# Decoder layer: causal attention, cross-attention and a 4-bit gated feed-forward

A Trainium2 kernel in raw Bass, and a series of changes to it. Each change is traced through the code, then its result is given.

The kernel keeps the residual `xacc` of eight blocks in SBUF and runs causal self-attention over groups of four heads: `LAST` groups in a `Fori` loop, then the last group unrolled. A group is a software pipeline of ten slots, in which PE, ACT, Vector and Pool each issue their share of scores, softmax, transposes, value products and output projection. The last group also runs cross-attention and the third normalisation, trailing by a few slots and ending in a tail of slots 10 to 13, while the first feed-forward weights are unpacked, scaled and split. Most operands are split into a high and a low part, so that three matmul passes give the product. All ordering is by hand-written semaphore counts, some of them started at `PRIME`; each PSUM bank and each two-deep SBUF buffer is reused only after a wait that covers its last reader.

## The inputs

The reference program's inputs, by name, type and shape:

~~~text
x: float32 [8, 128, 512]
ctx_4096: float32 [8, 128, 512]
L0_attn_w_q: float32 [512, 4096]
L0_attn_w_k: float32 [512, 1024]
L0_attn_w_v: float32 [512, 1024]
L0_attn_w_o: float32 [4096, 512]
L0_ffn_gate_qweight: int32 [64, 1376]
L0_ffn_gate_scales: float16 [4, 1376]
L0_ffn_gate_zeros: int32 [4, 172]
L0_ffn_up_qweight: int32 [64, 1376]
L0_ffn_up_scales: float16 [4, 1376]
L0_ffn_up_zeros: int32 [4, 172]
L0_ffn_down_qweight: int32 [172, 512]
L0_ffn_down_scales: float16 [11, 512]
L0_ffn_down_zeros: int32 [11, 64]
~~~

## The kernel

This version passes the check below. Parts that the changes do not touch are left out, as marked.

~~~python
from contextlib import ExitStack
import concourse.bass as bass
from concourse import mybir
ALU = mybir.AluOpType
ACT = mybir.ActivationFunctionType
AX_X = mybir.AxisListType.X
F32 = mybir.dt.float32
F32R = mybir.dt.float32r
F16 = mybir.dt.float16
I32 = mybir.dt.int32
P = 128
EPS = 1e-5
MASKED = -1e30
NIBBLES = 8
PRIME = 2
def decoder_kernel(nc, x, ctx_in, w_q, w_k, w_v, w_o,
                   gate_q, gate_s, gate_z, up_q, up_s, up_z, down_q, down_s, down_z, out):
    NB, S, H = x.shape
    T = NB * S
    HC = H // P
    NG = w_k.shape[1] // P
    HG = w_q.shape[1] // w_k.shape[1]
    HALF = 512
    NH = T // HALF
    BH = HALF // S
    INTER = gate_q.shape[1]
    NT = (INTER + P - 1) // P
    SCALE = float(P) ** -0.5
    assert S == P and H == HALF and NH == 2 and HG == 4 and NG % 2 == 0
    HBLK = ["k", "v"] + [f"q{j}" for j in range(HG)]
    BLOCKS = [(u, 1) for u in HBLK] + [(u, 0) for u in HBLK]
    NBLK = len(BLOCKS)
    FILL = {0: [0, 1], 1: [2, 3], 2: [4], 3: [5], 4: [6], 5: [7], 6: [8], 7: [9], 8: [10], 9: [11]}
    TURN_V = {1: 1, 6: 0}
    CTX_FILL = {t: (2 * (t - 2), 2 * (t - 2) + 1) for t in range(2, 2 + NB // 2)}
    SLOTS = NB + 2
    AT_NORM2, AT_SIM, AT_NORM3 = 3, 4, 6
    ALL_SLOTS = NB + AT_NORM3
    EARLY = 4
    EARLY_TILES = 2
    EARLY_UNPACK = {1: 0, 2: 1, 3: 2, 4: 3}
    EARLY_SCALE = {2: 0, 3: 1, 5: 2, 6: 3}
    EARLY_SECOND = {4: 0, 5: 1, 6: 2, 7: 3}
    SPLIT = {0: ["o0", "o1"], 1: ["o2", "o3"], 2: ["k"], 3: ["v"], 4: ["q0"], 5: ["q1"], 6: ["q2"], 7: ["q3"]}
    FIRST_UNITS = len(HBLK)
    UNITS = len(HBLK) + HG
    with ExitStack() as stack:
        def sem(name):
            return stack.enter_context(nc.semaphore(name))
        def allocator(scope):
            return lambda name, shape, dt=F32: scope.enter_context(nc.sbuf_tensor(name, shape, dt))
        sb = allocator(stack)
        xacc = sb("xacc", [P, NB, H])
        xn = sb("xn", [P, 2, H])
        ident = sb("ident", [P, P])
        causal = sb("causal", [P, P])
# ... lines 57 to 60 left out
        halfneg = sb("halfneg", [P, 1])
        xm = sb("xm", [P, 2, H])
        f_q = sb("f_q", [P, 2, 2, HC, P], I32)
        f_z = sb("f_z", [P, 2, 2, HC, P // NIBBLES], I32)
# ... lines 65 to 81 left out
        psum = stack.enter_context(nc.psum_tensor("psum", [P, 8, HALF], F32))
        BK_S, BK_T, BK_PV, BK_O, BK_VT, BK_PROJ = 0, 2, 4, 6, 1, (3, 5)
        BK_XT, BK_XS, BK_XC, BK_FT = BK_VT, 7, 3, 5
        CTX_BANK = [BK_XS] * 4 + [BK_FT] * 4
        def gate_up_bank(r, m, h):
            return 4 * r + 2 * m + h
# ... lines 88 to 192 left out
        FIRST_BLOCKS = len(HBLK)
        CTX_BLOCKS = NG * NBLK
        LAST = NG - 1
        ATT = NG * NB
        TILES = NB
        def weight(unit, raw=False):
            kind, j = unit[0], int(unit[1:] or 0)
            if raw:
                return {"k": lambda: wk_raw[:], "v": lambda: wv_raw[:],
# ... lines 202 to 204 left out
        def width(n):
            return min(P, INTER - n * P)
        block = stack.enter_context(nc.Block())
        @block.sync
        def _(sp):
# ... lines 210 to 253 left out
            for g in range(NG):
                before = g * UNITS + (0 if g == 0 else HG)
                if g + 1 < NG:
                    sp.wait_ge(w_lo, before + 1)
# ... lines 258 to 268 left out
            for c in range(NT):
                done = 2 * (NT - 1) if c == 0 else 2 * NT + c - 1
                sp.wait_ge(fm_ready, done)
                sp.wait_ge(fw_ready, done)
# ... lines 273 to 278 left out
        def _(pe):
            for s in (score_done, pt_done, pv_done, o_done, gu_done):
                pe.sem_inc(s, PRIME)
            def passes(dst, a_hi, a_lo, b_hi, b_lo, start, stop):
                pe.matmul(dst, a_hi, b_hi, start=start, stop=False)
                pe.matmul(dst, a_hi, b_lo, start=False, stop=False)
                return pe.matmul(dst, a_lo, b_hi, start=False, stop=stop)
            def turn_tile(bank, src):
                for c in range(HC):
                    mm = pe.transpose(psum[:, bank, c * P:(c + 1) * P], src[:, c * P:(c + 1) * P], ident[:])
                return mm
# ... lines 290 to 296 left out
            def turn_v():
                for k in range(BH):
                    mm = pe.transpose(psum[:, BK_VT, k * P:(k + 1) * P], vt[:, k * P:(k + 1) * P], ident[:])
                mm.then_inc(vt_done, 1)
# ... lines 301 to 316 left out
            for i in range(NB - BH, FIRST_BLOCKS):
                pe.wait_ge(w_lo, i + 1)
                pe.wait_ge(proj_out, i - 1)
                project(HBLK[i], 0, BK_PROJ[i % 2])
            def out_heads(g, u):
                step = g * NB
                pe.wait_ge(atlo_ready, step + u + 1 + PRIME)
                pe.wait_ge(w_lo, g * UNITS + FIRST_UNITS + HG)
                pe.wait_ge(o_added, step + u + PRIME)
                for j in range(HG):
                    mm = passes(psum[:, BK_O, :], at_hi[:, u % 2, j, :], at_lo[:, u % 2, j, :],
                                wo_hi[:, j, :], wo_lo[:, j, :], j == 0, j == HG - 1)
                mm.then_inc(o_done, 1)
            def turn_context(t, k):
                if t in CTX_FILL:
                    b = CTX_FILL[t][k]
                    if b == 0:
                        pe.wait_ge(ld_cx, 16)
                    elif CTX_BANK[b] == CTX_BANK[b - 1]:
                        pe.wait_ge(cx_out, b)
                    else:
                        pe.wait_ge(proj_out, CTX_BLOCKS)
                    turn_tile(CTX_BANK[b], cx[:, b, :]).then_inc(cx_turned, 1)
            def cross_scores(t):
                b = t - AT_SIM
                if 0 <= b < NB:
                    pe.wait_ge(ln_hi[1], b + 1)
                    pe.wait_ge(cx_out, max(b + 1, CTX_BANK.index(BK_FT)))
                    if b >= 1:
                        pe.wait_ge(xs_exp, b)
                    for c in range(HC):
                        mm = pe.matmul(psum[:, BK_XS, 0:P], query_t[:, b % 2, c, :],
                                       cxt[:, c, b * P:(b + 1) * P], start=(c == 0), stop=(c == HC - 1))
                    mm.then_inc(xs_done, 1)
            def turn_queries(t):
                b = t - AT_NORM2
                if 0 <= b < NB:
                    pe.wait_ge(ln_ready[1], b + 1)
                    if b >= 1:
                        pe.wait_ge(ln_hi[1], b)
                    else:
                        pe.wait_ge(vt_lo, NG * NH)
                    turn_tile(BK_XT, xn[:, b % 2, :]).then_inc(ln_turned[1], 1)
            def cross_output(t):
                b = t - AT_SIM
                if 0 <= b < NB:
                    pe.wait_ge(xs_prob, b + 1)
                    if b == 0:
                        pe.wait_ge(proj_out, CTX_BLOCKS)
                    else:
                        pe.wait_ge(x_added, b)
                    pe.matmul(psum[:, BK_XC, :], xprobs[:, b % 2, :], cx[:, b, :],
                              start=True, stop=True).then_inc(xc_done, 1)
            def turn_third(t):
                b = t - AT_NORM3
                if 0 <= b < NB:
                    pe.wait_ge(ln_ready[2], b + 1)
                    if b >= 1:
                        pe.wait_ge(ln_lo[2], b)
                    else:
                        pe.wait_ge(cx_out, NB)
                    turn_tile(BK_FT, xm[:, b % 2, :]).then_inc(ln_turned[2], 1)
            def group(g, more):
                step, blocks = g * NB, g * NBLK + FIRST_BLOCKS
                for t in range(SLOTS):
                    if t < NB:
                        pe.wait_ge(masked, step + t + PRIME)
                        pe.wait_ge(proj_out, blocks + (0 if t < BH else len(HBLK)))
                        for j in range(HG):
                            mm = pe.matmul(psum[:, BK_S, j * P:(j + 1) * P],
                                           qt[:, j, t * P:(t + 1) * P], kt[:, t * P:(t + 1) * P],
                                           start=True, stop=True)
                        mm.then_inc(score_done, 1)
                    if 1 <= t <= NB:
                        u = t - 1
                        pe.wait_ge(prob_ready, step + u + 1)
                        pe.wait_ge(ptlo_ready, step + u + PRIME)
                        for j in range(HG):
                            mm = pe.transpose(psum[:, BK_T, j * P:(j + 1) * P], probs[:, u % 2, j, :], ident[:])
                        mm.then_inc(pt_done, 1)
                    if t in TURN_V and (more or TURN_V[t] == 1):
                        n = TURN_V[t]
                        i = BLOCKS.index(("v", n))
                        pe.wait_ge(proj_out, blocks + i + 1)
                        pe.wait_ge(vt_lo, g * NH + (2 - n))
                        turn_v()
                    if not more:
                        turn_context(t, 0)
                    for i in FILL[t]:
                        unit, n = BLOCKS[i]
                        if n == 0 and not more:
                            continue
                        k = HBLK.index(unit)
                        pe.wait_ge(w_lo, g * UNITS + (k + 1 if n == 1 else FIRST_UNITS + HG + k + 1))
                        pe.wait_ge(proj_out, blocks + i - 1)
                        project(unit, n, BK_PROJ[i % 2])
                    if not more:
                        cross_scores(t)
                        if t >= EARLY:
                            out_heads(g, t - 2)
                        turn_queries(t)
                    if 1 <= t <= NB:
                        u = t - 1
                        pe.wait_ge(ptlo_ready, step + u + 1 + PRIME)
                        pe.wait_ge(vt_lo, g * NH + (1 if u < BH else 2))
                        pe.wait_ge(atlo_ready, step + u + PRIME)
                        passes(psum[:, BK_PV, :], v_hi[:, u, :], v_lo[:, u, :],
                               pt_hi[:].rearrange("p a b -> p (a b)"), pt_lo[:].rearrange("p a b -> p (a b)"),
                               True, True).then_inc(pv_done, 1)
                    if not more:
                        turn_context(t, 1)
                        cross_output(t)
                        turn_third(t)
                    if t >= 2 and (more or t < EARLY):
                        out_heads(g, t - 2)
            with pe.Fori(0, LAST) as g:
                group(g, True)
            group(LAST, False)
            def gate_up(n, r, w, m, h):
                pe.wait_ge(flo_ready, n * 2 + m + 1)
                for c in range(HC):
                    cols = slice(h * HALF, (h + 1) * HALF)
                    mm = passes(psum[0:w, gate_up_bank(r, m, h), :], f_hi[:, r, m, c, 0:w],
                                f_lo[:, r, m, c, 0:w], ft_hi[:, c, cols], ft_lo[:, c, cols],
                                c == 0, c == HC - 1)
                if h == NH - 1:
                    mm.then_inc(gu_done, 1)
            def inner_tile(n, r, w):
                pe.wait_ge(int_ready, n + PRIME - 1)
                for m in range(2):
                    for h in range(NH):
                        gate_up(n, r, w, m, h)
            for t in range(SLOTS, ALL_SLOTS):
                cross_scores(t)
                turn_queries(t)
                k = t - SLOTS
                if k == 0:
                    pe.wait_ge(ln_lo[2], BH)
                    pe.wait_ge(o_added, ATT + PRIME)
                if k < EARLY_TILES * 2:
                    gate_up(k // 2, k // 2, P, k % 2, 0)
                cross_output(t)
                turn_third(t)
            pe.wait_ge(ln_lo[2], NB)
            for n in range(EARLY_TILES):
                for m in range(2):
                    gate_up(n, n, P, m, 1)
            with pe.Fori(0, (NT - 3 - EARLY_TILES) // 2) as pair:
                for r in range(2):
                    inner_tile(pair * 2 + EARLY_TILES + r, r, P)
            for n in range(NT - 3, NT):
                inner_tile(n, n % 2, width(n))
            last_r = (NT - 1) % 2
            free_last = [gate_up_bank(last_r, m, h) for h in range(NH) for m in range(2)]
            free_first = [b for b in range(NB) if b not in free_last]
            for c in range(NT):
                w, r, m = width(c), (NT + c) % 2, (c // 2) % 2
                pe.wait_ge(flo_ready, 2 * NT + c + 1)
                pe.wait_ge(intlo_ready, c + 1 + PRIME)
                for b in free_first + free_last if c == 0 else range(NB):
                    if c == 0 and b == free_first[0]:
                        pe.wait_ge(int_ready, NT - 1 + PRIME)
                    if c == 0 and b == free_last[0]:
                        pe.wait_ge(int_ready, NT + PRIME)
                    mm = passes(psum[:, b, :], int_hi[0:w, c, b * P:(b + 1) * P], int_lo[0:w, c, b * P:(b + 1) * P],
# ... lines 482 to 488 left out
        def _(act):
            def split_first(unit):
                act.copy(weight(unit)[0], weight(unit, raw=True)).then_inc(w_hi, 1)
            def tile_first(b, k, hi, bank):
                act.wait_ge(ln_turned[k], b + 1)
                act.copy(hi[:, :, b * P:(b + 1) * P],
                         psum[:, bank, :].rearrange("p (c t) -> p c t", c=HC)).then_inc(ln_hi[k], 1)
            def project_out(unit, n, bank):
                cols = slice(n * HALF, (n + 1) * HALF)
                dst = vt[:] if unit == "v" else kt[:, cols] if unit == "k" else qt[:, int(unit[1:]), cols]
                act.copy(dst, psum[:, bank, :]).then_inc(proj_out, 1)
            def v_first(n):
                act.copy(v_hi[:, n * BH:(n + 1) * BH, :],
                         psum[:, BK_VT, :].rearrange("p (a b) -> p a b", a=BH)).then_inc(vt_hi, 1)
            def first_unit(i):
                act.wait_ge(ld_w[HBLK[i][0]], 16)
                split_first(HBLK[i])
            def normalise(b, k, dst):
                act.wait_ge(rstd_ready[k], b + 1)
                if b >= 2:
                    act.wait_ge(ln_turned[k], b - 1)
                act.activation(dst[:, b % 2, :], xacc[:, b, :], ACT.Identity, bias=shift[:, b:b + 1],
                               scale=rstd[:, b:b + 1]).then_inc(ln_ready[k], 1)
            for i in range(NB + 1):
                if i < NB:
                    normalise(i, 0, xn)
                if i >= 1:
                    tile_first(i - 1, 0, xt_hi, (BK_T, BK_VT)[(i - 1) % 2])
# ... lines 517 to 528 left out
            def context_first(t, k):
                if t in CTX_FILL:
                    b = CTX_FILL[t][k]
                    act.wait_ge(cx_turned, b + 1)
                    act.copy(cxt[:, :, b * P:(b + 1) * P],
                             psum[:, CTX_BANK[b], :].rearrange("p (c t) -> p c t", c=HC)).then_inc(cx_out, 1)
            def cross_exp(t):
                b = t - AT_SIM
                if 0 <= b < NB:
                    act.wait_ge(xs_neg, b + 1)
                    if b >= 2:
                        act.wait_ge(xc_done, b - 1)
                    act.activation(xprobs[:, b % 2, :], psum[:, BK_XS, 0:P], ACT.Exp,
                                   bias=xneg[:, b % 2:b % 2 + 1], scale=SCALE,
                                   accum_out=xsum[:, b % 2:b % 2 + 1]).then_inc(xs_exp, 1)
                b = t - AT_NORM2
                if 0 <= b < NB:
                    normalise(b, 1, xn)
            def queries_out(t):
                b = t - AT_NORM2
                if 0 <= b < NB:
                    act.wait_ge(ln_turned[1], b + 1)
                    if b >= 2:
                        act.wait_ge(xs_done, b - 1)
                    act.copy(query_t[:, b % 2], psum[:, BK_XT, :].rearrange("p (c t) -> p c t", c=HC)
                             ).then_inc(ln_hi[1], 1)
            def third(t):
                b = t - AT_NORM3
                if 0 <= b < NB:
                    normalise(b, 2, xm)
                    tile_first(b, 2, ft_hi, BK_FT)
            def early_first(unit):
                act.wait_ge(fw_ready, unit + 1)
                act.wait_ge(proj_done, CTX_BLOCKS)
                act.copy(f_hi[:, unit // 2, unit % 2], f_w[:, unit % 2]).then_inc(fhi_ready, 1)
            def group(g, more):
                step, blocks = g * NB, g * NBLK + FIRST_BLOCKS
                for t in range(SLOTS):
                    if 1 <= t <= NB:
                        u = t - 1
                        act.wait_ge(pt_done, step + u + 1 + PRIME)
                        act.wait_ge(pv_done, step + u + PRIME)
                        act.copy(pt_hi[:], psum[:, BK_T, :].rearrange("p (a b) -> p a b", a=HG)
                                 ).then_inc(pthi_ready, 1)
                    if t < NB:
                        act.wait_ge(neg_ready, step + t + 1)
                        for j in range(HG):
                            e = act.activation(probs[:, t % 2, j, :], probs[:, t % 2, j, :], ACT.Exp,
                                               bias=negmax[:, t % 2, j:j + 1], scale=SCALE,
                                               accum_out=rowsum[:, t % 2, j:j + 1])
                        e.then_inc(exp_done, 1)
                    if t in TURN_V and (more or TURN_V[t] == 1):
                        n = TURN_V[t]
                        act.wait_ge(vt_done, g * NH + (3 - n))
                        act.wait_ge(pv_done, step + (0 if n == 1 else BH) + PRIME)
                        v_first(n)
                    if not more:
                        context_first(t, 0)
                    for i in FILL[t]:
                        unit, n = BLOCKS[i]
                        if n == 0 and not more:
                            continue
                        act.wait_ge(proj_done, blocks + i + 1)
                        if unit == "v":
                            act.wait_ge(vt_done, g * NH + (2 - n))
                        else:
                            act.wait_ge(score_done, step + (0 if n == 1 else BH) + PRIME)
                        project_out(unit, n, BK_PROJ[i % 2])
                    if not more:
                        cross_exp(t)
                        queries_out(t)
                    if 1 <= t <= NB:
                        u = t - 1
                        act.wait_ge(pv_done, step + u + 1 + PRIME)
                        act.wait_ge(o_done, step + u - 1 + PRIME)
                        act.copy(at_hi[:, u % 2], psum[:, BK_PV, :].rearrange("p (a b) -> p a b", a=HG)
                                 ).then_inc(athi_ready, 1)
                    if not more:
                        context_first(t, 1)
                        third(t)
                        if t in EARLY_SECOND:
                            early_first(EARLY_SECOND[t])
                    for unit in SPLIT.get(t, ()):
                        if unit[0] == "o":
                            if unit == "o0":
                                act.wait_ge(ld_w["o"], g * 16 + 16)
                                act.wait_ge(o_done, step + PRIME)
                            split_first(unit)
                        elif more:
                            act.wait_ge(ld_w[unit[0]], g * 16 + 32)
                            act.wait_ge(proj_done, blocks + BLOCKS.index((unit, 1)) + 1)
                            split_first(unit)
            with act.Fori(0, LAST) as g:
                group(g, True)
            group(LAST, False)
            for t in range(SLOTS, ALL_SLOTS):
                cross_exp(t)
                queries_out(t)
                third(t)
            def weight_first(unit, r, m, before, w):
                act.wait_ge(fw_ready, unit + 1)
                act.wait_ge(gu_done, before + PRIME)
                act.copy(f_hi[:, r, m, :, 0:w], f_w[:, m, :, 0:w]).then_inc(fhi_ready, 1)
            def tile_weights(n, r, w):
                for m in range(2):
                    weight_first(n * 2 + m, r, m, n * 2 + m - 3, w)
            def down_weights(c):
                w, r, m = width(c), (NT + c) % 2, (c // 2) % 2
                act.wait_ge(fw_ready, 2 * NT + c + 1)
                act.wait_ge(gu_done, (2 * (NT - 2 + c % 2) + m + 1 if c < 4 else 2 * NT + c - 3) + PRIME)
                act.copy(f_hi[0:w, r, m], f_w[0:w, c % 2]).then_inc(fhi_ready, 1)
            def inner(n, r, w):
                act.wait_ge(gu_done, n * 2 + 1 + PRIME)
                act.wait_ge(int_ready, n + PRIME)
                gate = psum[0:w, 4 * r:4 * r + 2, :].rearrange("p a b -> p (a b)")
                act.activation(f_sig[0:w, :], gate, ACT.Sigmoid).then_inc(sig_ready, 1)
            def inner_first(n, w):
                act.wait_ge(int_ready, n + 1 + PRIME)
                act.copy(int_hi[0:w, bass.ds(n, 1), :].rearrange("p a b -> p (a b)"),
                         f_int[0:w, :]).then_inc(inthi_ready, 1)
            inner(0, 0, P)
            tile_weights(2, 0, P)
            inner_first(0, P)
            inner(1, 1, P)
            inner_first(1, P)
            with act.Fori(0, (NT - 3 - EARLY_TILES) // 2) as pair:
                for r in range(2):
                    n = pair * 2 + EARLY_TILES + r
                    inner(n, r, P)
                    tile_weights(n + 1, 1 - r, P)
                    inner_first(n, P)
            for n in range(NT - 3, NT):
                inner(n, n % 2, width(n))
                if n + 1 < NT:
                    tile_weights(n + 1, (n + 1) % 2, width(n + 1))
                else:
                    down_weights(0)
                inner_first(n, width(n))
# ... lines 667 to 674 left out
        def _(pool):
# ... lines 676 to 688 left out
            def after(ins):
                steps[0] += 1
                ins.then_inc(rstd_step, 1)
                pool.wait_ge(rstd_step, steps[0])
            def inverse_deviation(b, k):
                v, r, n = vareps[:, b:b + 1], rstd[:, b:b + 1], newton[:, b:b + 1]
                pool.wait_ge(var_ready[k], b + 1)
                after(pool.tensor_scalar(v, meanvar[:, b, 1:2], EPS, 1.0, ALU.add, ALU.mult))
                after(pool.tensor_tensor(r, v, halfneg[:], ALU.pow))
                after(pool.tensor_tensor(n, r, r, ALU.mult))
                after(pool.tensor_tensor(n, n, v, ALU.mult))
                after(pool.tensor_scalar(n, n, -0.5, 1.5, ALU.mult, ALU.add))
                after(pool.tensor_tensor(r, r, n, ALU.mult))
                pool.tensor_scalar(shift[:, b:b + 1], meanvar[:, b, 0:1], r, -1.0, ALU.mult,
                                   ALU.mult).then_inc(rstd_ready[k], 1)
            def split_second(unit, count):
                hi, lo = weight(unit)
                pool.wait_ge(w_hi, count)
                pool.tensor_tensor(lo, weight(unit, raw=True), hi.bitcast(F32), ALU.subtract).then_inc(w_lo, 1)
            for b in range(NB):
                inverse_deviation(b, 0)
                if b >= BH:
                    split_second(HBLK[b - BH], b - BH + 1)
            for i in range(NB - BH, FIRST_UNITS):
                split_second(HBLK[i], i + 1)
            def group(g, more):
                step, n = g * NB, 0
                for t in range(SLOTS):
                    if t < NB:
                        pool.wait_ge(inv_ready, step + t + 1)
                        pool.tensor_tensor(probs[:, t % 2], probs[:, t % 2],
                                           rowinv[:, t % 2, :].unsqueeze(2).to_broadcast([P, HG, P]),
                                           ALU.mult).then_inc(prob_ready, 1)
                    for unit in SPLIT.get(t, ()):
                        if unit[0] == "o" or more:
                            n += 1
                            split_second(unit, g * UNITS + FIRST_UNITS + n)
                    if not more:
                        cross(t)
                        if t in EARLY_SECOND:
                            unit = EARLY_SECOND[t]
                            second(unit, unit % 2, unit // 2, P)
                        if t in EARLY_SCALE:
                            unit = EARLY_SCALE[t]
                            if unit >= 2:
                                pool.wait_ge(flo_ready, unit - 1)
                            scaled(unit, unit % 2, unit // 2, P)
            def cross(t):
                b = t - AT_NORM3 + 1
                if 0 <= b < NB:
                    inverse_deviation(b, 2)
                b = t - AT_NORM2 + 1
                if 0 <= b < NB:
                    inverse_deviation(b, 1)
            def scaled(unit, m, r, w):
                pool.wait_ge(fm_ready, unit + 1)
                pool.tensor_tensor(f_w[:, m, :, 0:w], f_m[:, m, :, 0:w], f_s[:, r, m, :, 0:w],
                                   ALU.mult).then_inc(fw_ready, 1)
            def second(unit, m, r, w):
                pool.wait_ge(fhi_ready, unit + 1)
                pool.tensor_tensor(f_lo[:, r, m, :, 0:w], f_w[:, m, :, 0:w],
                                   f_hi[:, r, m, :, 0:w].bitcast(F32), ALU.subtract).then_inc(flo_ready, 1)
            with pool.Fori(0, LAST) as g:
                group(g, True)
            group(LAST, False)
            for t in range(SLOTS, ALL_SLOTS):
                cross(t)
            def tile_weights(n, r, w):
                for m in range(2):
                    pool.wait_ge(flo_ready, n * 2 + m - 1)
                    scaled(n * 2 + m, m, r, w)
                for m in range(2):
                    second(n * 2 + m, m, r, w)
            def down_weights(c):
                w, r, unit, m = width(c), (NT + c) % 2, 2 * NT + c, c % 2
                pool.wait_ge(fm_ready, unit + 1)
                pool.wait_ge(flo_ready, unit - 1)
                pool.tensor_tensor(f_w[0:w, m], f_m[0:w, m], f_s[0:w, r, 0], ALU.mult).then_inc(fw_ready, 1)
                pool.wait_ge(fhi_ready, unit + 1)
                k = (c // 2) % 2
                pool.tensor_tensor(f_lo[0:w, r, k], f_w[0:w, m], f_hi[0:w, r, k].bitcast(F32),
                                   ALU.subtract).then_inc(flo_ready, 1)
            def inner_second(n, w):
                pool.wait_ge(inthi_ready, n + 1)
                at = bass.ds(n, 1)
                pool.tensor_tensor(int_lo[0:w, at, :].rearrange("p a b -> p (a b)"), f_int[0:w, :],
                                   int_hi[0:w, at, :].rearrange("p a b -> p (a b)").bitcast(F32),
                                   ALU.subtract).then_inc(intlo_ready, 1)
            tile_weights(2, 0, P)
            inner_second(0, P)
            inner_second(1, P)
            with pool.Fori(0, (NT - 3 - EARLY_TILES) // 2) as pair:
                for r in range(2):
                    n = pair * 2 + EARLY_TILES + r
                    tile_weights(n + 1, 1 - r, P)
                    inner_second(n, P)
            for n in range(NT - 3, NT):
                if n + 1 < NT:
                    tile_weights(n + 1, (n + 1) % 2, width(n + 1))
                else:
                    down_weights(0)
                inner_second(n, width(n))
            for c in range(1, NT):
                down_weights(c)
        @block.vector
        def _(dve):
# ... lines 795 to 797 left out
            def after(ins):
                steps[0] += 1
                ins.then_inc(stat_step, 1)
                dve.wait_ge(stat_step, steps[0])
            def count(b, k):
                after(dve.bn_stats(stats[:, b, :], xacc[:, b, :]))
                dve.bn_aggr(meanvar[:, b, :], stats[:, b, :]).then_inc(var_ready[k], 1)
            def tile_second(b, k, hi, lo, bank):
                dve.wait_ge(ln_hi[k], b + 1)
                cols = slice(b * P, (b + 1) * P)
                dve.tensor_tensor(lo[:, :, cols], psum[:, bank, :].rearrange("p (c t) -> p c t", c=HC),
                                  hi[:, :, cols].bitcast(F32), ALU.subtract).then_inc(ln_lo[k], 1)
# ... lines 810 to 825 left out
            def cross_max(t):
                b = t - AT_SIM
                if 0 <= b < NB:
                    r = slice(b % 2, b % 2 + 1)
                    dve.wait_ge(xs_done, b + 1)
                    dve.tensor_reduce(xmax[:, r], psum[:, BK_XS, 0:P], AX_X, ALU.max).then_inc(xs_max, 1)
                    dve.wait_ge(xs_max, b + 1)
                    dve.tensor_scalar(xneg[:, r], xmax[:, r], -SCALE, None, ALU.mult).then_inc(xs_neg, 1)
            def cross_inverse(t):
                b = t - AT_SIM
                if 0 <= b < NB:
                    r = slice(b % 2, b % 2 + 1)
                    dve.wait_ge(xs_exp, b + 1)
                    dve.reciprocal(xinv[:, r], xsum[:, r]).then_inc(xs_inv, 1)
                    dve.wait_ge(xs_inv, b + 1)
                    dve.tensor_scalar(xprobs[:, b % 2, :], xprobs[:, b % 2, :], xinv[:, r], None,
                                      ALU.mult).then_inc(xs_prob, 1)
            def third_second(t):
                b = t - AT_NORM3
                if 0 <= b < NB:
                    tile_second(b, 2, ft_hi, ft_lo, BK_FT)
            def add_heads(g, u):
                dve.wait_ge(o_done, g * NB + u + 1 + PRIME)
                dve.tensor_tensor(xacc[:, u, :], psum[:, BK_O, :], xacc[:, u, :],
                                  ALU.add).then_inc(o_added, 1)
            def add_and_count(g, u):
                add_heads(g, u)
                dve.wait_ge(o_added, g * NB + u + 1 + PRIME)
                count(u, 1)
            def cross_last(t):
                b = t - AT_NORM3 + 1
                if 0 <= b < NB:
                    dve.wait_ge(xc_done, b + 1)
                    dve.tensor_tensor(xacc[:, b, :], psum[:, BK_XC, :], xacc[:, b, :],
                                      ALU.add).then_inc(x_added, 1)
                    dve.wait_ge(x_added, b + 1)
                    count(b, 2)
            def group(g, more):
                step = g * NB
                for t in range(SLOTS + 1 if more else SLOTS):
                    if t < NB:
                        r = t % 2
                        dve.wait_ge(score_done, step + t + 1 + PRIME)
                        dve.wait_ge(pt_done, step + t - 1 + PRIME)
                        dve.tensor_tensor(probs[:, r], psum[:, BK_S, :].rearrange("p (a b) -> p a b", a=HG),
                                          causal[:].unsqueeze(1).to_broadcast([P, HG, P]),
                                          ALU.add).then_inc(masked, 1)
                        dve.wait_ge(masked, step + t + 1 + PRIME)
                        dve.tensor_reduce(rowmax[:, r, :], probs[:, r], AX_X, ALU.max).then_inc(maxed, 1)
                        dve.wait_ge(maxed, step + t + 1)
                        dve.tensor_scalar(negmax[:, r, :], rowmax[:, r, :], -SCALE, None,
                                          ALU.mult).then_inc(neg_ready, 1)
                    if 1 <= t <= NB:
                        u = t - 1
                        dve.wait_ge(pthi_ready, step + u + 1)
                        dve.tensor_tensor(pt_lo[:], psum[:, BK_T, :].rearrange("p (a b) -> p a b", a=HG),
                                          pt_hi[:].bitcast(F32), ALU.subtract).then_inc(ptlo_ready, 1)
                    if not more:
                        cross_max(t)
                    if t >= 3 and (more or t < EARLY):
                        add_heads(g, t - 3)
                    if t < NB:
                        dve.wait_ge(exp_done, step + t + 1)
                        dve.reciprocal(rowinv[:, t % 2, :], rowsum[:, t % 2, :]).then_inc(inv_ready, 1)
                    if not more:
                        cross_inverse(t)
                        if t > AT_SIM:
                            cross_last(t)
                        if t == EARLY - 1:
                            dve.wait_ge(o_added, step + t - 2 + PRIME)
                            count(t - 3, 1)
                        if t >= EARLY:
                            add_and_count(g, t - 2)
                    if t in TURN_V and (more or TURN_V[t] == 1):
                        dve.wait_ge(vt_hi, g * NH + (3 - TURN_V[t]))
                        v_second(TURN_V[t])
                    if 1 <= t <= NB:
                        u = t - 1
                        dve.wait_ge(athi_ready, step + u + 1)
                        dve.tensor_tensor(at_lo[:, u % 2], psum[:, BK_PV, :].rearrange("p (a b) -> p a b", a=HG),
                                          at_hi[:, u % 2].bitcast(F32), ALU.subtract).then_inc(atlo_ready, 1)
                    if not more:
                        if t == EARLY - 1:
                            add_and_count(g, t - 2)
                        third_second(t)
                        if t in EARLY_UNPACK:
                            unit = EARLY_UNPACK[t]
                            unpack(unit % 2, unit // 2, P, TILE_LOADS, unit, 3 * unit, unit > 0)
            dve.wait_ge(consts_dve, 1)
            TILE_LOADS = 16 * 2 * (HC + 2)
            DOWN_LOADS = 16 * 3
            def unpack(m, r, w, loads, unit, group_step, free, down=False):
                dve.wait_ge(ld_f[r], loads)
                if down:
                    q, z = f_q[0:w, r, 0], f_z[0:w, r, 0].rearrange("p a b -> p (a b)")
                    zn, dst = f_zn[0:w].rearrange("p a b -> p (a b)"), f_m[0:w, m]
                    zb = z.unsqueeze(2).to_broadcast([w, H // NIBBLES, NIBBLES])
                    zo = zn.rearrange("p (a b) -> p a b", b=NIBBLES)
                    sh = z_shift[0:w].unsqueeze(1).to_broadcast([w, H // NIBBLES, NIBBLES])
                    zn = f_zn[0:w]
                    rows = w
                else:
                    zw = w // NIBBLES
                    q, z = f_q[:, r, m, :, 0:w], f_z[:, r, m, :, 0:zw]
                    zn, dst = f_zn[:, :, 0:w], f_m[:, m, :, 0:w]
                    zb = z.unsqueeze(3).to_broadcast([P, HC, zw, NIBBLES])
                    zo = zn.rearrange("p c (a b) -> p c a b", b=NIBBLES)
                    sh = z_shift[:].unsqueeze(1).unsqueeze(1).to_broadcast([P, HC, zw, NIBBLES])
                    rows = P
                if free:
                    dve.wait_ge(fm_ready, unit)
                dve.tensor_scalar(q, q, q_shift[0:rows, 0:1], 15, ALU.logical_shift_right,
                                  ALU.bitwise_and).then_inc(fq_step, 1)
                dve.tensor_tensor(zo, zb, sh, ALU.logical_shift_right).then_inc(fq_step, 1)
                dve.wait_ge(fq_step, group_step + 2)
                dve.tensor_scalar(zn, zn, 15, None, ALU.bitwise_and).then_inc(fq_step, 1)
                dve.wait_ge(fq_step, group_step + 3)
                if not isinstance(unit, int) or unit >= 2:
                    dve.wait_ge(fw_ready, unit - 1)
                dve.scalar_tensor_tensor(dst, q, -1.0, zn, ALU.add, ALU.subtract).then_inc(fm_ready, 1)
            with dve.Fori(0, LAST) as g:
                group(g, True)
            group(LAST, False)
            for t in range(SLOTS, ALL_SLOTS):
                cross_max(t)
                cross_inverse(t)
                cross_last(t)
                third_second(t)
                k = t - SLOTS
                if k < 4:
                    unpack(k % 2, k // 2, P, 2 * TILE_LOADS, 4 + k, 3 * (4 + k), True)
            assert ALL_SLOTS - SLOTS == 4
            def tile_weights(n, r, w, uses):
                for m in range(2):
                    unpack(m, r, w, uses * TILE_LOADS + TILE_LOADS, n * 2 + m, n * 6 + 3 * m, True)
            def down_weights(c):
                r = (NT + c) % 2
                tiles = (NT + 1 - r) // 2
                loads = tiles * TILE_LOADS + (c // 2 + 1) * DOWN_LOADS
                unpack(c % 2, r, width(c), loads, 2 * NT + c, 6 * NT + 3 * c, True, down=True)
            def inner(n, r, w):
                gate = psum[0:w, 4 * r:4 * r + 2, :].rearrange("p a b -> p (a b)")
                up = psum[0:w, 4 * r + 2:4 * r + 4, :].rearrange("p a b -> p (a b)")
                dve.wait_ge(sig_ready, n + 1)
                dve.tensor_tensor(f_sig[0:w, :], gate, f_sig[0:w, :], ALU.mult).then_inc(gs_ready, 1)
                dve.wait_ge(gs_ready, n + 1)
# ... lines 972 to 976 left out
            with dve.Fori(0, (NT - 3 - EARLY_TILES) // 2) as pair:
                for r in range(2):
                    n = pair * 2 + EARLY_TILES + r
                    tile_weights(n + 2, r, P, pair + 2)
                    inner(n, r, P)
            for n in range(NT - 3, NT):
                if n + 2 < NT:
                    tile_weights(n + 2, n % 2, width(n + 2), (n + 2) // 2)
                else:
                    down_weights(n + 2 - NT)
                inner(n, n % 2, width(n))
# ... lines 988 to 992 left out
_INS = ["x", "ctx_4096", "L0_attn_w_q", "L0_attn_w_k", "L0_attn_w_v", "L0_attn_w_o",
# ... lines 994 to 996 left out
def kernel(**inputs):
# ... lines 998 to 1002 left out
    for name in _INS:
        a = np.ascontiguousarray(inputs[name])
        arrays[f"in_{name}"] = a
        args.append(nc.dram_tensor(f"in_{name}", a.shape, mybir.dt.from_np(a.dtype), kind="ExternalInput").ap())
    shape = inputs["x"].shape
    args.append(nc.dram_tensor("out_0", shape, F32, kind="ExternalOutput").ap())
# ... lines 1009 to 1012 left out
~~~

## The check

Each version is built for the chip and then run in the instruction-level simulator with its race detector on. The run must end, and the outputs must be finite and agree with the reference within bounds. A version can fail by a data race (a PSUM bank conflict among them), a semaphore race, a deadlock, NaN or inf, wrong values, a read of memory that it has not written, or a refusal by the build. The simulator fills memory that was never written with NaN and refuses most reads of bytes that still belong to an earlier tile.

## Change 1, to the kernel above

~~~diff
--- before.py
+++ after.py
@@ -38,8 +38,8 @@
     ALL_SLOTS = NB + AT_NORM3
     EARLY = 4
     EARLY_TILES = 2
-    EARLY_UNPACK = {1: 0, 2: 1, 3: 2, 4: 3}
-    EARLY_SCALE = {2: 0, 3: 1, 5: 2, 6: 3}
+    EARLY_UNPACK = {1: 0, 2: 1, 3: 2, 4: 3, 8: 4, 9: 5}
+    EARLY_SCALE = {2: 0, 3: 1, 5: 2, 6: 3, 8: 4, 9: 5}
     EARLY_SECOND = {4: 0, 5: 1, 6: 2, 7: 3}
     SPLIT = {0: ["o0", "o1"], 1: ["o2", "o3"], 2: ["k"], 3: ["v"], 4: ["q0"], 5: ["q1"], 6: ["q2"], 7: ["q3"]}
     FIRST_UNITS = len(HBLK)
@@ -448,13 +448,13 @@
                         gate_up(n, r, w, m, h)
             for t in range(SLOTS, ALL_SLOTS):
                 cross_scores(t)
-                turn_queries(t)
                 k = t - SLOTS
                 if k == 0:
                     pe.wait_ge(ln_lo[2], BH)
                     pe.wait_ge(o_added, ATT + PRIME)
                 if k < EARLY_TILES * 2:
                     gate_up(k // 2, k // 2, P, k % 2, 0)
+                turn_queries(t)
                 cross_output(t)
                 turn_third(t)
             pe.wait_ge(ln_lo[2], NB)
@@ -544,6 +544,10 @@
                 b = t - AT_NORM2
                 if 0 <= b < NB:
                     normalise(b, 1, xn)
+            def third_norm(t):
+                b = t - AT_NORM3
+                if 0 <= b < NB:
+                    normalise(b, 2, xm)
             def queries_out(t):
                 b = t - AT_NORM2
                 if 0 <= b < NB:
@@ -555,7 +559,6 @@
             def third(t):
                 b = t - AT_NORM3
                 if 0 <= b < NB:
-                    normalise(b, 2, xm)
                     tile_first(b, 2, ft_hi, BK_FT)
             def early_first(unit):
                 act.wait_ge(fw_ready, unit + 1)
@@ -570,6 +573,8 @@
                         act.wait_ge(pv_done, step + u + PRIME)
                         act.copy(pt_hi[:], psum[:, BK_T, :].rearrange("p (a b) -> p a b", a=HG)
                                  ).then_inc(pthi_ready, 1)
+                    if not more:
+                        third_norm(t)
                     if t < NB:
                         act.wait_ge(neg_ready, step + t + 1)
                         for j in range(HG):
@@ -595,8 +600,8 @@
                             act.wait_ge(score_done, step + (0 if n == 1 else BH) + PRIME)
                         project_out(unit, n, BK_PROJ[i % 2])
                     if not more:
-                        cross_exp(t)
-                        queries_out(t)
+                        if t > EARLY:
+                            cross_exp(t)
                     if 1 <= t <= NB:
                         u = t - 1
                         act.wait_ge(pv_done, step + u + 1 + PRIME)
@@ -604,8 +609,11 @@
                         act.copy(at_hi[:, u % 2], psum[:, BK_PV, :].rearrange("p (a b) -> p a b", a=HG)
                                  ).then_inc(athi_ready, 1)
                     if not more:
+                        if t <= EARLY:
+                            cross_exp(t)
+                        third(t)
+                        queries_out(t)
                         context_first(t, 1)
-                        third(t)
                         if t in EARLY_SECOND:
                             early_first(EARLY_SECOND[t])
                     for unit in SPLIT.get(t, ()):
@@ -623,6 +631,7 @@
             group(LAST, False)
             for t in range(SLOTS, ALL_SLOTS):
                 cross_exp(t)
+                third_norm(t)
                 queries_out(t)
                 third(t)
             def weight_first(unit, r, m, before, w):
@@ -732,14 +741,16 @@
                             unit = EARLY_SCALE[t]
                             if unit >= 2:
                                 pool.wait_ge(flo_ready, unit - 1)
-                            scaled(unit, unit % 2, unit // 2, P)
+                            scaled(unit, unit % 2, unit // 2 % 2, P)
             def cross(t):
-                b = t - AT_NORM3 + 1
+                b = t - AT_NORM3 + (1 if t <= SLOTS else 2)
                 if 0 <= b < NB:
                     inverse_deviation(b, 2)
                 b = t - AT_NORM2 + 1
                 if 0 <= b < NB:
                     inverse_deviation(b, 1)
+                if t == SLOTS:
+                    inverse_deviation(t - AT_NORM3 + 2, 2)
             def scaled(unit, m, r, w):
                 pool.wait_ge(fm_ready, unit + 1)
                 pool.tensor_tensor(f_w[:, m, :, 0:w], f_m[:, m, :, 0:w], f_s[:, r, m, :, 0:w],
@@ -774,7 +785,8 @@
                 pool.tensor_tensor(int_lo[0:w, at, :].rearrange("p a b -> p (a b)"), f_int[0:w, :],
                                    int_hi[0:w, at, :].rearrange("p a b -> p (a b)").bitcast(F32),
                                    ALU.subtract).then_inc(intlo_ready, 1)
-            tile_weights(2, 0, P)
+            for m in range(2):
+                second(4 + m, m, 0, P)
             inner_second(0, P)
             inner_second(1, P)
             with pool.Fori(0, (NT - 3 - EARLY_TILES) // 2) as pair:
@@ -848,6 +860,10 @@
                 dve.wait_ge(o_done, g * NB + u + 1 + PRIME)
                 dve.tensor_tensor(xacc[:, u, :], psum[:, BK_O, :], xacc[:, u, :],
                                   ALU.add).then_inc(o_added, 1)
+            def early_unpack(t):
+                if t in EARLY_UNPACK:
+                    n, m = divmod(EARLY_UNPACK[t], 2)
+                    unpack(m, n % 2, P, (n // 2 + 1) * TILE_LOADS, 2 * n + m, 3 * (2 * n + m), n + m > 0)
             def add_and_count(g, u):
                 add_heads(g, u)
                 dve.wait_ge(o_added, g * NB + u + 1 + PRIME)
@@ -908,9 +924,7 @@
                         if t == EARLY - 1:
                             add_and_count(g, t - 2)
                         third_second(t)
-                        if t in EARLY_UNPACK:
-                            unit = EARLY_UNPACK[t]
-                            unpack(unit % 2, unit // 2, P, TILE_LOADS, unit, 3 * unit, unit > 0)
+                        early_unpack(t)
             dve.wait_ge(consts_dve, 1)
             TILE_LOADS = 16 * 2 * (HC + 2)
             DOWN_LOADS = 16 * 3
@@ -949,12 +963,12 @@
             for t in range(SLOTS, ALL_SLOTS):
                 cross_max(t)
                 cross_inverse(t)
-                cross_last(t)
+                if t == SLOTS:
+                    cross_last(t)
+                cross_last(t + 1)
                 third_second(t)
-                k = t - SLOTS
-                if k < 4:
-                    unpack(k % 2, k // 2, P, 2 * TILE_LOADS, 4 + k, 3 * (4 + k), True)
-            assert ALL_SLOTS - SLOTS == 4
+            for m in range(2):
+                unpack(m, 1, P, 2 * TILE_LOADS, 6 + m, 3 * (6 + m), True)
             def tile_weights(n, r, w, uses):
                 for m in range(2):
                     unpack(m, r, w, uses * TILE_LOADS + TILE_LOADS, n * 2 + m, n * 6 + 3 * m, True)
~~~

The change unpacks and scales units 4 and 5 inside the last group, gives `normalise(b, 2, xm)` its own `third_norm`, reorders `cross_exp`, `third`, `queries_out` and the tail, and advances `cross_last` and `inverse_deviation`. Two things are to be checked: whether `turn_queries` and the `pv_done` matmuls can proceed against ACT's order in every slot, and whether `cross_last(t + 1)` finds `xc_done` reachable.

On PE the order inside a slot of the last group is unchanged: `turn_queries(t)` stands before the `passes` that raise `pv_done`. In slot 3 it handles block 0 and waits `pe.wait_ge(ln_ready[1], b + 1)`, a count of 1, which `normalise(b, 1, xn)` inside `cross_exp(3)` raises. With `EARLY = 4`, ACT now calls `cross_exp(3)` after the `at_hi` copy, and that copy waits `act.wait_ge(pv_done, step + u + 1 + PRIME)` with u = 2, which is `step` + 5. `PRIME`, the earlier groups and blocks 0 and 1 give `step` + 4. The next increment is slot 3's own matmul, behind `turn_queries(3)`. PE waits for ACT and ACT for PE; Vector stops at `athi_ready` for block 2, and Pool behind it at `var_ready[1]` 2.

In the tail, `cross_last(11)` runs in slot 10 and needs `xc_done` 7. `cross_output(10)` raises it after `xs_prob` 7 and `x_added` 6, both from earlier Vector lines of that slot, so this wait is reachable in itself. The program stops in slot 3, before it.

Verdict: it deadlocks.

Result: the version deadlocked.

~~~text
DeadlockException: Deadlock detected!
simulate(): machine quiescent with 21 timeline(s) still parked — deadlock:
  core 0 I-1197: parked on SemWait { wait: SyncWait { sync_type: semaphore, id: 124, ant_name: Some("ln_ready1"), wait_mode: sem_ge_imm, wait_value: Some(1), wait_reg: None }, receive_overhead_ns: 12 }
  core 0 I-147: parked on SemWait { wait: SyncWait { sync_type: semaphore, id: 171, ant_name: Some("fw_ready"), wait_mode: sem_ge_imm, wait_value: Some(2), wait_reg: None }, receive_overhead_ns: 0 }
  core 0 I-2636: parked on SemWait { wait: SyncWait { sync_type: semaphore, id: 152, ant_name: Some("pv_done"), wait_mode: sem_ge_imm, wait_value: Some(61), wait_reg: None }, receive_overhead_ns: 4 }
[cut]
~~~

## Change 2, to the kernel above

~~~diff
--- before.py
+++ after.py
@@ -38,8 +38,8 @@
     ALL_SLOTS = NB + AT_NORM3
     EARLY = 4
     EARLY_TILES = 2
-    EARLY_UNPACK = {1: 0, 2: 1, 3: 2, 4: 3}
-    EARLY_SCALE = {2: 0, 3: 1, 5: 2, 6: 3}
+    EARLY_UNPACK = {1: 0, 2: 1, 3: 2, 4: 3, 8: 4, 9: 5, 10: 6, 13: 7}
+    EARLY_SCALE = {2: 0, 3: 1, 5: 2, 6: 3, 8: 4, 9: 5}
     EARLY_SECOND = {4: 0, 5: 1, 6: 2, 7: 3}
     SPLIT = {0: ["o0", "o1"], 1: ["o2", "o3"], 2: ["k"], 3: ["v"], 4: ["q0"], 5: ["q1"], 6: ["q2"], 7: ["q3"]}
     FIRST_UNITS = len(HBLK)
@@ -414,7 +414,6 @@
                         cross_scores(t)
                         if t >= EARLY:
                             out_heads(g, t - 2)
-                        turn_queries(t)
                     if 1 <= t <= NB:
                         u = t - 1
                         pe.wait_ge(ptlo_ready, step + u + 1 + PRIME)
@@ -423,12 +422,13 @@
                         passes(psum[:, BK_PV, :], v_hi[:, u, :], v_lo[:, u, :],
                                pt_hi[:].rearrange("p a b -> p (a b)"), pt_lo[:].rearrange("p a b -> p (a b)"),
                                True, True).then_inc(pv_done, 1)
+                    if t >= 2 and (more or t < EARLY):
+                        out_heads(g, t - 2)
                     if not more:
+                        turn_third(t)
+                        turn_queries(t)
                         turn_context(t, 1)
                         cross_output(t)
-                        turn_third(t)
-                    if t >= 2 and (more or t < EARLY):
-                        out_heads(g, t - 2)
             with pe.Fori(0, LAST) as g:
                 group(g, True)
             group(LAST, False)
@@ -448,13 +448,13 @@
                         gate_up(n, r, w, m, h)
             for t in range(SLOTS, ALL_SLOTS):
                 cross_scores(t)
-                turn_queries(t)
                 k = t - SLOTS
                 if k == 0:
                     pe.wait_ge(ln_lo[2], BH)
                     pe.wait_ge(o_added, ATT + PRIME)
                 if k < EARLY_TILES * 2:
                     gate_up(k // 2, k // 2, P, k % 2, 0)
+                turn_queries(t)
                 cross_output(t)
                 turn_third(t)
             pe.wait_ge(ln_lo[2], NB)
@@ -541,6 +541,9 @@
                     act.activation(xprobs[:, b % 2, :], psum[:, BK_XS, 0:P], ACT.Exp,
                                    bias=xneg[:, b % 2:b % 2 + 1], scale=SCALE,
                                    accum_out=xsum[:, b % 2:b % 2 + 1]).then_inc(xs_exp, 1)
+                b = t - AT_NORM3
+                if 0 <= b < NB:
+                    normalise(b, 2, xm)
                 b = t - AT_NORM2
                 if 0 <= b < NB:
                     normalise(b, 1, xn)
@@ -555,7 +558,6 @@
             def third(t):
                 b = t - AT_NORM3
                 if 0 <= b < NB:
-                    normalise(b, 2, xm)
                     tile_first(b, 2, ft_hi, BK_FT)
             def early_first(unit):
                 act.wait_ge(fw_ready, unit + 1)
@@ -595,8 +597,8 @@
                             act.wait_ge(score_done, step + (0 if n == 1 else BH) + PRIME)
                         project_out(unit, n, BK_PROJ[i % 2])
                     if not more:
-                        cross_exp(t)
-                        queries_out(t)
+                        if t > EARLY:
+                            cross_exp(t)
                     if 1 <= t <= NB:
                         u = t - 1
                         act.wait_ge(pv_done, step + u + 1 + PRIME)
@@ -604,8 +606,11 @@
                         act.copy(at_hi[:, u % 2], psum[:, BK_PV, :].rearrange("p (a b) -> p a b", a=HG)
                                  ).then_inc(athi_ready, 1)
                     if not more:
+                        if t <= EARLY:
+                            cross_exp(t)
+                        third(t)
+                        queries_out(t)
                         context_first(t, 1)
-                        third(t)
                         if t in EARLY_SECOND:
                             early_first(EARLY_SECOND[t])
                     for unit in SPLIT.get(t, ()):
@@ -732,7 +737,7 @@
                             unit = EARLY_SCALE[t]
                             if unit >= 2:
                                 pool.wait_ge(flo_ready, unit - 1)
-                            scaled(unit, unit % 2, unit // 2, P)
+                            scaled(unit, unit % 2, unit // 2 % 2, P)
             def cross(t):
                 b = t - AT_NORM3 + 1
                 if 0 <= b < NB:
@@ -774,7 +779,8 @@
                 pool.tensor_tensor(int_lo[0:w, at, :].rearrange("p a b -> p (a b)"), f_int[0:w, :],
                                    int_hi[0:w, at, :].rearrange("p a b -> p (a b)").bitcast(F32),
                                    ALU.subtract).then_inc(intlo_ready, 1)
-            tile_weights(2, 0, P)
+            for m in range(2):
+                second(4 + m, m, 0, P)
             inner_second(0, P)
             inner_second(1, P)
             with pool.Fori(0, (NT - 3 - EARLY_TILES) // 2) as pair:
@@ -848,6 +854,10 @@
                 dve.wait_ge(o_done, g * NB + u + 1 + PRIME)
                 dve.tensor_tensor(xacc[:, u, :], psum[:, BK_O, :], xacc[:, u, :],
                                   ALU.add).then_inc(o_added, 1)
+            def early_unpack(t):
+                if t in EARLY_UNPACK:
+                    n, m = divmod(EARLY_UNPACK[t], 2)
+                    unpack(m, n % 2, P, (n // 2 + 1) * TILE_LOADS, 2 * n + m, 3 * (2 * n + m), n + m > 0)
             def add_and_count(g, u):
                 add_heads(g, u)
                 dve.wait_ge(o_added, g * NB + u + 1 + PRIME)
@@ -908,9 +918,7 @@
                         if t == EARLY - 1:
                             add_and_count(g, t - 2)
                         third_second(t)
-                        if t in EARLY_UNPACK:
-                            unit = EARLY_UNPACK[t]
-                            unpack(unit % 2, unit // 2, P, TILE_LOADS, unit, 3 * unit, unit > 0)
+                        early_unpack(t)
             dve.wait_ge(consts_dve, 1)
             TILE_LOADS = 16 * 2 * (HC + 2)
             DOWN_LOADS = 16 * 3
@@ -951,10 +959,7 @@
                 cross_inverse(t)
                 cross_last(t)
                 third_second(t)
-                k = t - SLOTS
-                if k < 4:
-                    unpack(k % 2, k // 2, P, 2 * TILE_LOADS, 4 + k, 3 * (4 + k), True)
-            assert ALL_SLOTS - SLOTS == 4
+                early_unpack(t)
             def tile_weights(n, r, w, uses):
                 for m in range(2):
                     unpack(m, r, w, uses * TILE_LOADS + TILE_LOADS, n * 2 + m, n * 6 + 3 * m, True)
~~~

The change moves later unpacks and scales into earlier slots, moves `turn_queries` and `turn_third` on the tensor engine, and reorders `normalise`, `cross_exp`, `third` and `queries_out` on ACT. Two things are to be checked: whether the PE and ACT orders around `pv_done`, `ln_ready[1]` and `ln_turned[2]` admit progress in every slot, and whether `f_w` and `f_m` are free when units 4 to 7 overwrite them.

In slots 3 and 4 ACT makes the `at_hi` copy, which waits for `pv_done`, and then `cross_exp(t)`, which raises `ln_ready[1]`. PE now issues the `pv_done` matmul before `turn_queries(t)`. That matmul awaits `ptlo_ready` and `atlo_ready`, which Vector raises ahead of its `cross_inverse(t)`, so nothing there needs ACT's later lines. From slot 6 PE takes `turn_third`, then `turn_queries`, and ACT takes `third`, then `queries_out`, with `ln_ready[2]` raised earlier in `cross_exp(t)`. In the tail both take the queries first. Each wait looks to a line that the other engine can reach.

`unpack` overwrites `f_m[:, m]` after `dve.wait_ge(fw_ready, unit - 1)`: counts 3 to 6 for units 4 to 7, raised by `scaled` for units 2 to 5 in Pool's slots 5, 6, 8 and 9, the last readers. `scaled` overwrites `f_w[:, m]` for units 4 and 5 after `flo_ready` 3 and 4, from `second` in slots 6 and 7, which had awaited ACT's copy through `fhi_ready`. Units 6 and 7 wait for `flo_ready` 5 and 6 in `tile_weights`.

Verdict: it passes the check.

Result: the version passed the check.

## Change 3, on top of change 2

~~~diff
--- before.py
+++ after.py
@@ -558,6 +558,7 @@
             def third(t):
                 b = t - AT_NORM3
                 if 0 <= b < NB:
+                    normalise(b, 2, xm)
                     tile_first(b, 2, ft_hi, BK_FT)
             def early_first(unit):
                 act.wait_ge(fw_ready, unit + 1)
~~~

The change adds a `normalise(b, 2, xm)` call before `tile_first` in `third`, while `cross_exp` keeps its own such call. Two things are to be checked: whether every write of `xm` is ordered against the transpose that `turn_third` makes from it, and whether the values of `ln_ready[2]` correspond to the blocks that `turn_third` awaits.

In slot 6, b is 0 in both places: `cross_exp(6)` runs `normalise(0, 2, xm)`, and `third(6)` now runs it again into the same `xm[:, 0, :]`. Between them ACT issues `normalise(3, 1, xn)` and the `at_hi` copy, which waits for `pv_done`. PE's matmul behind that count had awaited `ptlo_ready`, which reaches back to ACT's `pt_hi` copy at the head of the slot and to nothing later on ACT. The second call's own wait, `rstd_ready[2]` 1, was met before the first, and `if b >= 2` skips `ln_turned[2]`. ACT starts the two in queue order, but no semaphore shows that the first write of `xm` has finished. Nor is the second ordered against `turn_third(6)`, which may read once `ln_ready[2]` is 1.

The counts slip as well: block 0 alone raises `ln_ready[2]` to 2. `turn_third(7)` awaits 2 and `ln_lo[2]` 1, so PE may transpose `xm[:, 1, :]` before `cross_exp(7)` writes it. Block 0's rewrite stores equal values, but this later read could spoil the result on a chip; the double write is simply met a slot earlier.

Verdict: it fails with a data race.

Result: the version failed with a data race.

~~~text
RaceCondition: Single-core race (core 0)
WRITE(xm) without proper synchronization with prior op WRITE(xm) which is Activation instruction #603, but this WRITE is only synchronized with Activation instructions through #597.
Prior Instruction I-2706 : ACT Activation wait:S[rstd_ready2]>=1 out=[dt.float32@xm_set:[[1024, 128], [1, 512]]] in=[dt.float32@xacc_set:[[4096, 128], [1, 512]], dt.float32@shift_set:[[8, 128], [1, 1]], dt.float32@rstd_set:[[8, 128], [1, 1]], 0] func=ActivationFunctionType.Identity  update:S[ln_ready2]++1
Current Instruction I-2714 : ACT Activation wait:S[rstd_ready2]>=1 out=[dt.float32@xm_set:[[1024, 128], [1, 512]]] in=[dt.float32@xacc_set:[[4096, 128], [1, 512]], dt.float32@shift_set:[[8, 128], [1, 1]], dt.float32@rstd_set:[[8, 128], [1, 1]], 0] func=ActivationFunctionType.Identity  update:S[ln_ready2]++1
~~~
